# A change to a kernel

A Trainium2 kernel in Tile. Each change is traced through the code before it is run; then its result is given, and at the end why.

## The inputs

From the reference program:

~~~python
kernel_name = 'mk_adj_resnorm_d2_adj_512_36f99a'
def setup_inputs(seed: int = 0):
    np.random.seed(seed)
    _w = jnp.asarray
    def _rec_inputs():
        import jax
        import jax.numpy as jnp
        _gk = jax.random.key(seed)
        x = -0.0005207 + 1.001 * jax.random.normal(jax.random.fold_in(_gk, 1), (4096, 512), jnp.float32)
        _a = jax.random.bernoulli(jax.random.fold_in(_gk, 2), 0.000976562, (4096, 4096))
        adj = _a.astype(jnp.int32)
        return x, adj
    x, adj = _rec_inputs()
    def _L0_gnn_setup():
        import jax, jax.numpy as jnp
        import numpy as np
        N = 4096
        F_IN = 512
        F_OUT = 64
        HEADS = 8
        ALPHA = 0.2
        NEG_INF = -9000000000000000.0
        key = jax.random.key(seed)
        k1, k2, k3, k4 = jax.random.split(key, 4)
        x = jax.random.normal(k1, (N, F_IN), dtype=jnp.float32)
        adj = jax.random.randint(k2, (N, N), 0, 2, dtype=jnp.int32)
        limW = 1.414 * float(np.sqrt(6.0 / (F_IN + F_OUT)))
        lima = 1.414 * float(np.sqrt(6.0 / (2 * F_OUT + 1)))
        W = jax.random.uniform(k3, (HEADS, F_IN, F_OUT), minval=-limW, maxval=limW, dtype=jnp.float32)
        a = jax.random.uniform(k4, (HEADS, 2 * F_OUT), minval=-lima, maxval=lima, dtype=jnp.float32)
        return {'x': x, 'adj': adj, 'W': W, 'a': a}
    _L0_gnn_all = _L0_gnn_setup()
    _L0_gnn_in = {k: v for k, v in _L0_gnn_all.items() if k in ('W', 'a', )}
    del _L0_gnn_all
    def _L1_gnn_setup():
        import jax, jax.numpy as jnp
        import numpy as np
        N, D_IN, D_OUT = (8192, 512, 512)
        key = jax.random.key(seed)
        ks = jax.random.split(key, 8)
        scale_in = 1.0 / np.sqrt(D_IN)
        scale_cat = 1.0 / np.sqrt(2 * D_OUT)
        return {'x': jax.random.normal(ks[0], (N, D_IN), dtype=jnp.float32), 'adj': jax.random.randint(ks[1], (N, N), 0, 2, dtype=jnp.int32), 'W_self': jax.random.uniform(ks[2], (D_IN, D_OUT), jnp.float32, -scale_in, scale_in), 'b_self': jax.random.uniform(ks[3], (D_OUT,), jnp.float32, -scale_in, scale_in), 'W_nb': jax.random.uniform(ks[4], (D_IN, D_OUT), jnp.float32, -scale_in, scale_in), 'b_nb': jax.random.uniform(ks[5], (D_OUT,), jnp.float32, -scale_in, scale_in), 'W_comb': jax.random.uniform(ks[6], (2 * D_OUT, D_OUT), jnp.float32, -scale_cat, scale_cat), 'b_comb': jax.random.uniform(ks[7], (D_OUT,), jnp.float32, -scale_cat, scale_cat)}
    _L1_gnn_all = _L1_gnn_setup()
    _L1_gnn_in = {k: v for k, v in _L1_gnn_all.items() if k in ('W_self', 'b_self', 'W_nb', 'b_nb', 'W_comb', 'b_comb', )}
    del _L1_gnn_all
    return {
        "x": x,
        "adj": adj,
        "L0_gnn_W": _L0_gnn_in["W"],
        "L0_gnn_a": _L0_gnn_in["a"],
        "L1_gnn_W_self": _L1_gnn_in["W_self"],
        "L1_gnn_b_self": _L1_gnn_in["b_self"],
        "L1_gnn_W_nb": _L1_gnn_in["W_nb"],
        "L1_gnn_b_nb": _L1_gnn_in["b_nb"],
        "L1_gnn_W_comb": _L1_gnn_in["W_comb"],
        "L1_gnn_b_comb": _L1_gnn_in["b_comb"],
    }
~~~

## The kernel

This version passes the check below. Parts that the changes do not touch are left out, as marked.

~~~python
from contextlib import ExitStack
import concourse.bass as bass
import concourse.tile as tile
from concourse import mybir
from concourse.bass import ts
from concourse.masks import make_identity
from concourse._compat import with_exitstack
F32 = mybir.dt.float32
BF16 = mybir.dt.bfloat16
I8 = mybir.dt.int8
I32 = mybir.dt.int32
AF = mybir.ActivationFunctionType
OP = mybir.AluOpType
AX = mybir.AxisListType
PSUM = bass.MemoryType.PSUM
P = 128
SLOPE = 0.2
EPS = 1e-5
BIG = 1e30
U32 = mybir.dt.uint32
K0 = 3
KH = 2
KS = K0 + KH
KL = 16
KX = KL - K0
GA = 5
G = 4
FMAX = 30.0
SHIFT = 136 * 512
@with_exitstack
def kernel_body(
    ctx: ExitStack,
    tc: tile.TileContext,
    x: bass.AP,
    adj: bass.AP,
    w0: bass.AP,
    a0: bass.AP,
    w_self: bass.AP,
    b_self: bass.AP,
    w_nb: bass.AP,
    b_nb: bass.AP,
    w_comb: bass.AP,
    b_comb: bass.AP,
    out: bass.AP,
):
    nc = tc.nc
    flag_pool = ctx.enter_context(tc.tile_pool(name="flag", bufs=1))
    flag = flag_pool.tile([1, 1], I32, name="flag")
    listed_layers(tc, flag, x, adj, w0, a0, w_self, b_self, w_nb, b_nb, w_comb, b_comb, out)
    fl = nc.values_load(flag[0:1, 0:1])
    with tc.If(fl > 0):
        dense_layers(tc, x, adj, w0, a0, w_self, b_self, w_nb, b_nb, w_comb, b_comb, out)
@with_exitstack
def listed_layers(
    ctx: ExitStack,
    tc: tile.TileContext,
    flag: bass.AP,
    x: bass.AP,
    adj: bass.AP,
    w0: bass.AP,
    a0: bass.AP,
    w_self: bass.AP,
    b_self: bass.AP,
    w_nb: bass.AP,
    b_nb: bass.AP,
    w_comb: bass.AP,
    b_comb: bass.AP,
    out: bass.AP,
):
    nc = tc.nc
    N, FIN = x.shape
    H, _, D = w0.shape
    NB = N // P
# ... lines 74 to 87 stand in the diff
    t1 = tc.dram_tile([N + 2, HD], F32, name="t1")
    const = ctx.enter_context(tc.tile_pool(name="const", bufs=1))
    ps = ctx.enter_context(tc.tile_pool(name="ps", bufs=1, space=PSUM))
    small = ctx.enter_context(tc.tile_pool(name="small", bufs=3))
    ident = const.tile([P, P], F32, name="ident")
    make_identity(nc, ident)
    triu = const.tile([P, P], BF16, name="triu")
    nc.gpsimd.memset(triu, 1.0)
    nc.gpsimd.affine_select(
        out=triu, in_=triu, compare_op=OP.is_gt, fill=0.0, base=0, pattern=[[1, P]],
        channel_multiplier=-1,
    )
    iota = const.tile([P, KH * P + 1], F32, name="iota")
    nc.gpsimd.iota(
        iota, [[1, KH * P + 1]], base=0, channel_multiplier=0,
        allow_small_or_imprecise_dtypes=True,
    )
    pidx = const.tile([P, KH], F32, name="pidx")
    nc.gpsimd.iota(
        pidx, [[P, KH]], base=0, channel_multiplier=1, allow_small_or_imprecise_dtypes=True
    )
    scale = const.tile([P, 1], I32, name="scale")
    nc.gpsimd.iota(scale, [[0, 1]], base=0, channel_multiplier=1)
    nc.vector.tensor_scalar(scale, scale, SEG - 1, None, OP.bitwise_and)
    nc.vector.tensor_scalar(
        scale, scale, float(SHIFT // SC), float(1 << 23), OP.add, OP.mult
    )
    fold = const.tile([P, 2, 32], BF16, name="fold")
    nc.vector.memset(fold, 0.0)
    half = const.tile([P, RG], BF16, name="half")
    nc.vector.tensor_copy(half, scale.bitcast(F32).to_broadcast([P, RG]))
    for sign in (1, -1):
        nc.gpsimd.affine_select(
            out=half, in_=half, compare_op=OP.is_ge, fill=0.0,
# ... lines 122 to 124 left out
    for k in range(2):
        nc.vector.tensor_copy(fold[:, k, k * RG : (k + 1) * RG], half)
    cols = const.tile([P, SC], BF16, name="cols")
    nc.vector.memset(cols, 0.0)
    tmp_cm = tc.tile_pool(name="tmp", bufs=1)
    tmp = tmp_cm.__enter__()
    c_hi = tmp.tile([2, SC], F32, name="c_hi")
    nc.gpsimd.iota(
# ... lines 133 to 135 left out
    c_lo = tmp.tile([2, SC], F32, name="c_lo")
    nc.gpsimd.iota(
# ... lines 138 to 141 left out
    nc.vector.tensor_scalar(isnt, pidx[0:2, 0:1], -1.0, 1.0, OP.mult, OP.add)
    nc.vector.tensor_scalar(c_hi, c_hi, isnt, None, OP.mult)
    nc.vector.scalar_tensor_tensor(
        cols[0:2, :], c_lo, pidx[0:2, 0:1], c_hi, OP.mult, OP.add
    )
    two = const.tile([P, 32], BF16, name="two")
    nc.vector.memset(two, 0.0)
    nc.vector.memset(two[0:2, :], 1.0)
    ones = const.tile([3, P], BF16, name="ones")
    nc.vector.memset(ones, 1.0)
    onec = const.tile([P, 1], F32, name="onec")
    nc.vector.memset(onec, 1.0)
    mhalf = const.tile([P, 1], F32, name="mhalf")
    nc.vector.memset(mhalf, -0.5)
    eps = const.tile([P, 1], F32, name="eps")
    nc.vector.memset(eps, EPS)
    oner = const.tile([1, P], F32, name="oner")
    nc.vector.memset(oner, 1.0)
# ... lines 160 to 166 stand in the diff
        None, OP.add,
    )
    es = const.tile([P, NB, KH, EX], F32, name="es")
    idx = const.tile([P, NB, KS], U32, name="idx")
    deg = const.tile([P, NB], F32, name="deg")
# ... lines 172 to 209 stand in the diff
                bp, lhsT=bcol[:, d : d + 1], rhs=wc[:, d, :], start=(d == 0), stop=(d == FB - 1)
# ... lines 211 to 233 stand in the diff
            nc.gpsimd.tensor_tensor(xacc, xacc, xs[:, b, :], OP.add)
    def transposed(b, wp, tag="tp"):
        tp = ps.tile([P, FB, P], F32, name=tag, bufs=1)
        for c in range(FB):
            nc.tensor.transpose(tp[:, c, :], xs[:, b, ts(c, P)], ident)
# ... lines 239 to 260 stand in the diff
                pm[:, c : c + 1], lhsT=xacc[:, ts(c, P)], rhs=inv_n, start=True, stop=True
# ... lines 262 to 295 stand in the diff
                nc.tensor.matmul(
                    key[ts(t, 32), :],
                    lhsT=two if k == 0 else fold[:, k - 1, :],
                    rhs=cols if k == 0 else ab[t // 2][:, 2 * (t % 2) + k - 1, :],
# ... lines 300 to 339 stand in the diff
        nc.vector.scalar_tensor_tensor(
            L[:, :, 0:KL], nb, float(2 - SHIFT), va, OP.add, OP.mult
# ... lines 342 to 379 stand in the diff
            OP.is_equal,
        )
# ... lines 382 to 388 stand in the diff
        s = pool.tile([P, KH, P], F32, name="own", bufs=4)
        for k in range(KH):
            E = es[:, b, k, :]
            if scaled:
                nc.vector.tensor_scalar(
                    s[:, k, :], iota[:, 1 : P + 1], E[:, KX + 2 : KX + 3],
                    E[:, KX + 1 : KX + 2], OP.is_equal, OP.mult,
                )
            else:
                nc.vector.tensor_scalar(
                    s[:, k, :], iota[:, 1 : P + 1], E[:, KX + 2 : KX + 3], None, OP.is_equal
                )
        return s
    def gather(table, b, gp):
        g = gp.tile([P, KS, TW], F32, name="g")
        for k in range(KS):
            nc.gpsimd.indirect_dma_start(
                out=g[:, k, 0 : table.shape[1]],
                out_offset=None,
                in_=table[:, :],
                in_offset=bass.IndirectOffsetOnAxis(ap=idx[:, b, k : k + 1], axis=0),
            )
        return g
    G0, OWN, ST, E, DN, PR, Y, NM, MV, RS = ({} for _ in range(10))
    def a_owners(b, wp):
        OWN[b] = owners(b, wp)
    def a_owned(b, wp):
        tq = ps.tile([P, KH, P], F32, name="sm", bufs=2)
        for k in range(KH):
            nc.tensor.transpose(tq[:, k, :], OWN[b][:, k, :], ident)
# ... lines 419 to 425 stand in the diff
            lst[:, b, KL + 3 :].unsqueeze(1).to_broadcast([P, K0, H]), OP.add,
        )
        nc.vector.tensor_add(e[:, K0:KS, :], gw[:, K0:KS, :], es[:, b, :, KX + 3 :])
        nc.vector.scalar_tensor_tensor(e, e, SLOPE, e, OP.mult, OP.max)
        nc.scalar.activation(e, e, AF.Exp)
    def a_shared_sum(b):
        DN[b] = ps.tile([P, H], F32, name="sm", bufs=2)
        for k in range(KH):
            nc.tensor.matmul(
                DN[b], lhsT=OWN[b][:, k, :], rhs=E[b][:, K0 + k, :],
                start=(k == 0), stop=(k == KH - 1),
            )
    def a_sum(b, wp):
        pd = DN[b]
        dn = DN[b] = wp.tile([P, H], F32, name="dn", bufs=2)
        nc.vector.tensor_reduce(
            dn, E[b][:, 0:K0, :].rearrange("p k h -> p h k"), AX.X, OP.add
        )
        nc.vector.tensor_add(dn, dn, pd)
        nc.vector.reciprocal(dn, dn)
    def a_reach(b):
        PR[b] = ps.tile([P, KH, H], F32, name="sm", bufs=2)
        for k in range(KH):
            nc.tensor.matmul(
                PR[b][:, k, :], lhsT=ST[b][:, k, :], rhs=DN[b], start=True, stop=True
            )
    def a_normed(b):
        e = E[b]
        nc.vector.tensor_tensor(
            e[:, 0:K0, :], e[:, 0:K0, :], DN[b].unsqueeze(1).to_broadcast([P, K0, H]), OP.mult
# ... lines 456 to 462 stand in the diff
        )
    def a_x(b):
# ... lines 465 to 480 stand in the diff
        bs = small.tile([P, nc.vector.BN_STATS_DIM], F32, name="ln_bs")
        MV[b] = small.tile([P, nc.vector.BN_AGGR_DIM], F32, name="ln_mv")
        nc.vector.bn_stats(bs, y)
        nc.vector.bn_aggr(MV[b], bs)
        RS[b] = small.tile([P, 1], F32, name="ln_rs")
        nc.vector.tensor_scalar(RS[b], MV[b][:, 1:2], EPS, None, OP.add)
        nc.gpsimd.tensor_tensor(RS[b], RS[b], mhalf, OP.pow)
    def a_norm(b):
        nc.vector.tensor_scalar(
            xs[:, b, :], Y[b], MV[b][:, 0:1], RS[b], OP.subtract, OP.mult
        )
    def a_z(b, xT, wp):
        pz = ps.tile([P, HD], F32, name="pw", bufs=2)
        for c in range(FB):
            nc.tensor.matmul(
                pz, lhsT=xT[:, c, :], rhs=m2[:, c, :], start=(c == 0), stop=(c == FB - 1)
            )
# ... lines 498 to 513 stand in the diff
        nc.vector.tensor_add(Y[b], Y[b], g[:, 2, 0:HD])
    def g_self(b, xT, m1):
        NM[b] = ps.tile([P, HD], F32, name="pw" if b % 2 else "nm", bufs=2)
        for c in range(FB):
            nc.tensor.matmul(
                NM[b], lhsT=xT[:, c, :], rhs=m1[:, c, :], start=(c == 0), stop=False
            )
        nc.tensor.matmul(NM[b], lhsT=ones, rhs=b3, start=False, stop=False)
    def g_shared(b, g):
        for k in range(KH):
            nc.tensor.matmul(
                NM[b], lhsT=OWN[b][:, k, :], rhs=g[:, K0 + k, 0:HD],
                start=False, stop=(k == KH - 1),
            )
    def g_moments(b):
        y = Y[b]
        nc.vector.scalar_tensor_tensor(
            y, y, lst[:, b, KL + 1 : KL + 2], NM[b], OP.mult, OP.add
        )
        nc.vector.scalar_tensor_tensor(y, y, 0.0, xs[:, b, :], OP.max, OP.add)
        bs = small.tile([P, nc.vector.BN_STATS_DIM], F32, name="ln_bs")
        MV[b] = small.tile([P, nc.vector.BN_AGGR_DIM], F32, name="ln_mv")
        nc.vector.bn_stats(bs, y)
        nc.vector.bn_aggr(MV[b], bs)
        RS[b] = small.tile([P, 1], F32, name="ln_rs")
        nc.scalar.activation(RS[b], MV[b][:, 1:2], AF.Sqrt, bias=eps)
    def g_norm(b, wp):
        nc.vector.reciprocal(RS[b], RS[b])
        sh = small.tile([P, 1], F32, name="ln_sh")
        nc.vector.tensor_scalar(sh, MV[b][:, 0:1], RS[b], -1.0, OP.mult, OP.mult)
        yo = wp.tile([P, HD + 2 * H], F32, name="row", bufs=2)
        nc.scalar.activation(yo[:, 0:HD], Y[b], AF.Identity, bias=sh, scale=RS[b])
# ... lines 546 to 636 stand in the diff
            G0[i - 1 + GA] = gather(t0, i - 1 + GA, gp)
        if on(i - 1):
            xT = transposed(i - 1, wp)
        if on(i + 1):
            a_normed(i + 1)
            a_weigh(i + 1, slice(2, KS))
            a_x(i + 1)
        if on(i + 2):
            a_weights(i + 2, wp)
        if on(i - 1):
            a_z(i - 1, xT, wp)
        if on(i):
            a_norm(i)
        if on(i + 1):
            a_one(i + 1)
            a_weigh(i + 1, slice(0, 2))
# ... lines 653 to 661 stand in the diff
        if on(i + 1):
            a_shared(i + 1)
        if on(i + 2):
            a_reach(i + 2)
        if i == -2:
            continue
# ... lines 668 to 705 stand in the diff
            g_norm(b - 1, wp)
        if b < NB:
            if b + 2 < NB:
                OWN[b + 2] = owners(b + 2, wp, scaled=True)
            g_moments(b)
            if b + GA - 1 < NB:
                G1[b + GA - 1] = gather(t1, b + GA - 1, gp)
        if b == 4:
            pf = ps.tile([1, 2], F32, name="sm", bufs=2)
            nc.tensor.matmul(pf, lhsT=onec, rhs=bsum[:, 0:2], start=True, stop=True)
            fl = small.tile([1, 2], F32, name="fl", bufs=1)
            nc.vector.tensor_scalar(fl, pf, 0.0, None, OP.not_equal)
            nc.vector.tensor_add(flag, fl[:, 0:1], fl[:, 1:2])
@with_exitstack
def dense_layers(
    ctx: ExitStack,
    tc: tile.TileContext,
    x: bass.AP,
    adj: bass.AP,
    w0: bass.AP,
    a0: bass.AP,
    w_self: bass.AP,
    b_self: bass.AP,
    w_nb: bass.AP,
    b_nb: bass.AP,
    w_comb: bass.AP,
    b_comb: bass.AP,
    out: bass.AP,
):
    nc = tc.nc
    N, FIN = x.shape
    H, _, D = w0.shape
    NB = N // P
    FB = FIN // P
    JC = 1024
    NJ = N // JC
    JB = JC // P
    IG = 512
    NG = N // IG
    IB = IG // P
    D1 = D + 1
    HH = H // 2
    maskT_d = [
        [tc.dram_tile([P, JB, IG], I8, name=f"maskT_{c}_{g}") for g in range(NG)] for c in range(NJ)
    ]
    f2_d = [tc.dram_tile([H, JC], F32, name=f"f2_{c}") for c in range(NJ)]
    ab_d = [tc.dram_tile([2 * H, IG], F32, name=f"ab_{g}") for g in range(NG)]
    dg_d = tc.dram_tile([2 * NB, P], F32, name="dg")
    const = ctx.enter_context(tc.tile_pool(name="const", bufs=1))
    ident = const.tile([P, P], F32, name="ident")
    make_identity(nc, ident)
    identb = const.tile([P, P], BF16, name="identb")
    nc.vector.tensor_copy(identb, ident)
    eps = const.tile([P, 1], F32, name="eps")
    nc.vector.memset(eps, EPS)
    negbig = const.tile([P, 1], F32, name="negbig")
    nc.vector.memset(negbig, -BIG)
    neg1 = const.tile([P, 1], F32, name="neg1")
    nc.vector.memset(neg1, -1.0)
    part = const.tile([P, P], F32, name="part")
    nc.vector.memset(part, 1.0 / P)
    f1 = const.tile([P, NB, H], F32, name="f1")
    f2 = const.tile([P, NB, H], F32, name="f2")
    f2_08 = const.tile([P, NB, H], F32, name="f2_08")
    f2_02 = const.tile([P, NB, H], F32, name="f2_02")
    csum = const.tile([P, H, D1], F32, name="csum")
    def layer_norm(y, dst, small):
        st = small.tile([P, IB, nc.vector.BN_STATS_DIM], F32, name="ln_st")
        mv = small.tile([P, IB, nc.vector.BN_AGGR_DIM], F32, name="ln_mv")
        rs = small.tile([P, IB], F32, name="ln_rs")
# ... lines 776 to 784 left out
    with tc.tile_pool(name="wh", bufs=1) as whp:
        wh = whp.tile([P, NB, H, D1], F32, name="wh")
        nc.vector.memset(wh[:, :, :, D : D + 1], 1.0)
        with (
            tc.tile_pool(name="p0c", bufs=1) as p0c,
            tc.tile_pool(name="p0", bufs=3) as p0,
            tc.tile_pool(name="p0ps", bufs=2, space=PSUM) as ps,
            tc.tile_pool(name="p0cs", bufs=1, space=PSUM) as ps1,
        ):
            w_sb = p0c.tile([P, FB, H, D], F32, name="w_sb")
# ... lines 795 to 798 left out
            cs = [ps1.tile([P, HH * D1], F32, name=f"cs{k}") for k in range(2)]
            for b in range(NB):
                xb = p0.tile([P, FIN], F32, name="xb")
                nc.sync.dma_start(xb, x[ts(b, P), :])
                tp = ps.tile([P, FB, P], F32, name="tp")
                for c in range(FB):
                    nc.tensor.transpose(tp[:, c, :], xb[:, ts(c, P)], ident)
                xT = p0.tile([P, FB, P], F32, name="xT")
                nc.scalar.copy(xT, tp)
                pw = ps.tile([P, H, D], F32, name="pw")
                for c in range(FB):
                    nc.tensor.matmul(
                        pw, lhsT=xT[:, c, :], rhs=w_sb[:, c], start=(c == 0), stop=(c == FB - 1)
                    )
                nc.scalar.copy(wh[:, b, :, 0:D], pw)
                for k, f in ((0, f1), (1, f2)):
                    pr = p0.tile([P, H, D], F32, name="pr")
# ... lines 816 to 840 left out
        with (
            tc.tile_pool(name="p1c", bufs=1) as p1c,
            tc.tile_pool(name="p1b", bufs=2) as p1b,
            tc.tile_pool(name="p1", bufs=3) as p1,
            tc.tile_pool(name="p1ps", bufs=4, space=PSUM) as ps,
            tc.tile_pool(name="p1pt", bufs=2, space=PSUM) as pst,
        ):
            fm = p1c.tile([P, NB, H, NJ], F32, name="fm")
            dgc = p1c.tile([P, NB, NJ], F32, name="dgc")
            for c in range(NJ):
                f2b = p1b.tile([P, H, JC], F32, name="f2b")
                nc.scalar.dma_start(f2b, f2_d[c].partition_broadcast(P))
                for g in range(NG):
                    stage = p1b.tile([P, JB, IG], I8, name="stage")
                    for k in range(IB):
                        b = g * IB + k
                        at = p1.tile([P, JC], I32, name="at", bufs=4)
# ... lines 858 to 862 left out
                        jk = p1.tile([P, JC], BF16, name="jk")
# ... lines 864 to 866 left out
                        tp = ps.tile([P, JB, P], BF16, name="tpm")
# ... lines 868 to 880 left out
            dg = p1c.tile([P, NB], F32, name="dg_c")
# ... lines 882 to 910 left out
        with (
            tc.tile_pool(name="p2m", bufs=6) as pm,
            tc.tile_pool(name="p2b", bufs=2) as pb,
            tc.tile_pool(name="p2e", bufs=5) as pe,
            tc.tile_pool(name="p2s", bufs=2) as sm,
            tc.tile_pool(name="p2ps", bufs=3, space=PSUM) as ps,
            tc.tile_pool(name="p2pt", bufs=2, space=PSUM) as pst,
# ... lines 918 to 966 left out
    with (
        tc.tile_pool(name="p3w", bufs=1) as pw,
        tc.tile_pool(name="p3m", bufs=2) as pm,
        tc.tile_pool(name="p3", bufs=2) as p3,
        tc.tile_pool(name="p3a", bufs=1, space=PSUM) as psa,
        tc.tile_pool(name="p3ps", bufs=2, space=PSUM) as ps,
    ):
# ... lines 974 to 977 left out
        wc = pw.tile([P, 2 * FB, FIN], F32, name="wc")
        nc.scalar.dma_start(wc, w_comb.rearrange("(c p) o -> p c o", p=P))
        bc = pw.tile([P, FIN], F32, name="bc")
# ... lines 981 to 988 left out
        for g in range(NG):
# ... lines 990 to 997 left out
            for c in range(NJ):
                mu = pm.tile([P, JB, IG], I8, name="mu")
                nc.sync.dma_start(mu, maskT_d[c][g])
                mf = pm.tile([P, JB, IG], F32, name="mf")
# ... lines 1002 to 1016 left out
            xT = p3.tile([P, FB, IG], F32, name="x1T", bufs=1)
            for f in range(FB):
                tp = ps.tile([P, IB, P], F32, name="mm")
# ... lines 1020 to 1066 left out
def kernel(**inputs):
# ... lines 1068 to 1074 left out
    for name in _INS:
        a = _np.ascontiguousarray(inputs[name])
        arrays[f"in_{name}_dram"] = a
        args.append(nc.dram_tensor(f"in_{name}_dram", a.shape, _mybir.dt.from_np(a.dtype), kind="ExternalInput").ap())
    for i, (shape, dtype) in enumerate(_OUTS):
        dt = _mybir.dt.from_np(_np.dtype(dtype))
        args.append(nc.dram_tensor(f"out_{i}_dram", shape, dt, kind="ExternalOutput").ap())
# ... lines 1082 to 1086 left out
~~~

## The check

Each version is built for the chip and then run in the instruction-level simulator with its race detector on. The run must end, and the outputs must be finite and agree with the reference within bounds. A version can fail by a data race, a semaphore race, a deadlock, NaN or inf, wrong values, a read of memory that it has not written, or a refusal by the build. The simulator fills memory that was never written with NaN and refuses most reads of bytes that still belong to an earlier tile. Tile gives a tile its slot at its first write; tiles of one tag take their slots in the order in which the code first writes them, while other ready work may be reordered; a deadlock over slots is found when the kernel is built. The race detector takes semaphore waits and drains, with what follows from them, as order. Queue order serves between TensorE's matmuls and transposes, except in the row-tile case below; on another engine it does not order a compute instruction's write after an earlier compute instruction's read, whatever the distance. It also counts as data races, when nothing orders them, two engines on one PSUM bank and 32-partition quadrant, reads included; two matmuls from different row tiles of one tiling mode into one bank and quadrant; and two Pool instructions in which different Q7 cores both read or both write the same 16 partitions, the cores being counted from each operand's start partition. A wait on an engine's compute instruction covers its earlier compute instructions. Most reads of SBUF or PSUM bytes last written under another tensor's name are refused, padding included.

## Change 1, to the kernel above

~~~diff
--- before.py
+++ after.py
@@ -74,14 +74,15 @@
     FB = FIN // P
     HD = H * D
     HH = HD // 2
-    HW = HH + H
-    TW = HD + H
+    FW = H + HD + H
+    HW = FW // 2
+    TW = H + HD
     SEG = 8
     SC = N // SEG
     RG = P // SEG
     NG = P // RG
     NH = 2
-    LW = NB - 2 * G
+    XL = 8
     NC = 32
     EX = KX + 2 + 1 + H
     t0 = tc.dram_tile([N + 2, TW], F32, name="t0")
@@ -160,7 +161,7 @@
     inv_n = const.tile([P, 1], F32, name="inv_n")
     nc.vector.memset(inv_n, 1.0 / N)
     xs = const.tile([P, NB, FIN], F32, name="xs")
-    fmax = const.tile([P, NB], F32, name="fmax")
+    fmax = const.tile([P, NB, 1], F32, name="fmax")
     lst = const.tile([P, NB, KL + 2 + 1 + H], F32, name="lst")
     nc.vector.tensor_scalar(
         lst[:, :, KL + 2 : KL + 3], pidx[:, 0:1].unsqueeze(1).to_broadcast([P, NB, 1]), 1.0,
@@ -172,38 +173,59 @@
     end = const.tile([P, NB], F32, name="end")
     asum = const.tile([P, NB, NH], F32, name="asum")
     m2 = const.tile([P, FB, HD], F32, name="m2")
+    m1 = const.tile([P, FB, HD], F32, name="m1")
     b3 = const.tile([3, HD], BF16, name="b3")
     brow = const.tile([1, HD], F32, name="brow")
     tmp_cm.__exit__(None, None, None)
-    def pads(xa):
-        pad = xa.tile([1, TW], F32, name="pad")
-        nc.vector.memset(pad[:, 0:HD], 0.0)
-        nc.vector.memset(pad[:, HD:TW], -BIG)
-        nc.scalar.dma_start(t0[0:1, :], pad)
-        nc.scalar.dma_start(t1[0:1, :], pad[:, 0:HD])
-        nc.scalar.dma_start(t1[1:2, :], pad[:, 0:HD])
+    def pads(wp):
+        pad = wp.tile([P, FW], F32, name="row", bufs=2)
+        nc.vector.memset(pad[0:1, 0:H], -BIG)
+        nc.vector.memset(pad[0:1, H:FW], 0.0)
+        nc.scalar.dma_start(t0[0:1, :], pad[0:1, 0:TW])
+        nc.scalar.dma_start(t1[0:1, :], pad[0:1, H:TW])
+        nc.scalar.dma_start(t1[1:2, :], pad[0:1, H:TW])
     def load_fold(k, w, fp):
         wr = fp.tile([P, FB, HD], F32, name="wr")
-        nc.scalar.dma_start(wr, w.rearrange("(c p) o -> p c o", p=P))
+        nc.sync.dma_start(wr, w.rearrange("(c p) o -> p c o", p=P))
         wc = fp.tile([P, FB, HD], F32, name="wc")
-        nc.scalar.dma_start(
+        nc.sync.dma_start(
             wc, w_comb[k * HD : (k + 1) * HD, :].rearrange("(c p) o -> p c o", p=P)
         )
-        bcol = fp.tile([P, FB], F32, name="bcol")
+        return wr, wc
+    def load_bias(k, wp):
+        bcol = wp.tile([P, FB], F32, name="bcol", bufs=1)
         with nc.allow_non_contiguous_dma(reason="a vector of 512"):
             nc.scalar.dma_start(bcol, (b_self, b_nb)[k].rearrange("(c p) -> p c", p=P))
-        return wr, wc, bcol
-    def split_bias(fp):
-        bc = fp.tile([1, HD], F32, name="bc")
+        return bcol
+    def split_bias(wp):
+        bc = wp.tile([P, HD], F32, name="y", bufs=2)[0:1, :]
         nc.scalar.dma_start(bc, b_comb.rearrange("(a o) -> a o", a=1))
         nc.vector.tensor_add(brow, brow, bc)
-        bb = fp.tile([1, 3, HD], BF16, name="bb")
         for k in range(3):
-            nc.vector.tensor_copy(bb[:, k, :], brow)
-            nc.vector.tensor_sub(brow, brow, bb[:, k, :])
-            nc.scalar.dma_start(b3[k : k + 1, :], bb[:, k, :])
-    def fold_weights(k, loaded, m, fp):
-        wr, wc, bcol = loaded
+            bb = wp.tile([P, KH * P], F32, name="own", bufs=4)[0:1, :].bitcast(BF16)
+            nc.vector.tensor_copy(bb, brow)
+            nc.vector.tensor_sub(brow, brow, bb)
+            nc.scalar.dma_start(b3[k : k + 1, :], bb)
+    def fold_weights(k, loaded, bcol, m, wp, last=None):
+        wr, wc = loaded
+        def turned(c):
+            tp = ps.tile([P, FB, P], F32, name="nm", bufs=2)
+            for d in range(FB):
+                nc.tensor.transpose(tp[:, d, :], wr[:, c, ts(d, P)], ident)
+            t = wp.tile([P, FB, P], F32, name="xT", bufs=2)
+            nc.scalar.copy(t, tp)
+            return t
+        wT = turned(0)
+        for c in range(FB):
+            nxt = turned(c + 1) if c + 1 < FB else last and last()
+            mp = ps.tile([P, HD], F32, name="pw", bufs=2)
+            for d in range(FB):
+                nc.tensor.matmul(
+                    mp, lhsT=wT[:, d, :], rhs=wc[:, d, :], start=(d == 0), stop=(d == FB - 1)
+                )
+            nc.scalar.copy(m[:, c, :], mp)
+            wT = nxt
+            yield
         bp = ps.tile([1, HD], F32, name="nm", bufs=2)
         for d in range(FB):
             nc.tensor.matmul(
@@ -211,23 +233,8 @@
             )
         if k == 0:
             nc.vector.tensor_add(brow, brow, bp)
-            split_bias(fp)
         else:
-            nc.scalar.copy(brow, bp)
-        wT = fp.tile([P, FB, HD], F32, name="wT")
-        for d in range(FB):
-            tp = ps.tile([P, FB, P], F32, name="nm", bufs=2)
-            for c in range(FB):
-                nc.tensor.transpose(tp[:, c, :], wr[:, c, ts(d, P)], ident)
-            nc.scalar.copy(wT[:, d, :], tp.rearrange("p c i -> p (c i)"))
-        for c in range(FB):
-            mp = ps.tile([P, HD], F32, name="pw", bufs=2)
-            for d in range(FB):
-                nc.tensor.matmul(
-                    mp, lhsT=wT[:, d, ts(c, P)], rhs=wc[:, d, :],
-                    start=(d == 0), stop=(d == FB - 1),
-                )
-            nc.scalar.copy(m[:, c, :], mp)
+            nc.vector.tensor_copy(brow, bp)
     def load_x(b, xacc):
         if b < NB:
             nc.sync.dma_start(xs[:, b, :], x[ts(b, P), :])
@@ -239,22 +246,20 @@
         t = wp.tile([P, FB, P], F32, name="xT", bufs=2)
         nc.scalar.copy(t, tp)
         return t
-    def node_block(b, xT, w_sb, wp):
-        wh = wp.tile([P, HD + 2 * H], F32, name="row", bufs=2)
-        for k in range(2):
-            pw = ps.tile([P, HW], F32, name="pw", bufs=2)
-            for c in range(FB):
-                nc.tensor.matmul(
-                    pw, lhsT=xT[:, c, :], rhs=w_sb[:, c, k, :], start=(c == 0), stop=(c == FB - 1)
-                )
-            nc.scalar.copy(wh[:, k * HH : (k + 1) * HH], pw[:, 0:HH])
-            nc.vector.tensor_copy(wh[:, HD + k * H : HD + (k + 1) * H], pw[:, HH:HW])
-        nc.scalar.dma_start(t0[2 + b * P : 2 + (b + 1) * P, :], wh[:, 0:TW])
-        nc.vector.tensor_copy(lst[:, b, KL + 3 :], wh[:, TW : TW + H])
+    def node_half(b, k, xT, w_sb, row):
+        pw = ps.tile([P, HW], F32, name="pw", bufs=2)
+        for c in range(FB):
+            nc.tensor.matmul(
+                pw, lhsT=xT[:, c, :], rhs=w_sb[:, c, k * HW : (k + 1) * HW],
+                start=(c == 0), stop=(c == FB - 1),
+            )
+        nc.vector.tensor_copy(row[:, k * HW : (k + 1) * HW], pw)
+    def node_rest(b, row):
+        nc.vector.tensor_copy(lst[:, b, KL + 3 :], row[:, TW:FW])
         nc.vector.tensor_reduce(
-            fmax[:, b : b + 1], wh[:, HD : HD + 2 * H], AX.X, OP.max, apply_absolute_value=True
-        )
-    def mean_row(w_sb, xacc, xa):
+            fmax[:, b, 0:1], row[:, 0:H], AX.X, OP.max, apply_absolute_value=True
+        )
+    def mean_row(w_sb, xacc, wp):
         pm = ps.tile([P, FB], F32, name="sm", bufs=2)
         for c in range(FB):
             nc.tensor.matmul(
@@ -262,34 +267,42 @@
             )
         xm = small.tile([P, FB], F32, name="xm", bufs=1)
         nc.vector.tensor_copy(xm, pm)
-        mr = xa.tile([1, TW], F32, name="mr")
+        mr = wp.tile([P, HD], F32, name="y", bufs=2)
+        mf = small.tile([1, H], F32, name="mf", bufs=1)
         for k in range(2):
             pq = ps.tile([1, HW], F32, name="sm", bufs=2)
             for c in range(FB):
                 nc.tensor.matmul(
-                    pq, lhsT=xm[:, c : c + 1], rhs=w_sb[:, c, k, :],
+                    pq, lhsT=xm[:, c : c + 1], rhs=w_sb[:, c, k * HW : (k + 1) * HW],
                     start=(c == 0), stop=(c == FB - 1),
                 )
-            nc.vector.tensor_copy(mr[:, k * HH : (k + 1) * HH], pq[:, 0:HH])
+            nc.vector.tensor_copy(
+                mr[0:1, k * HH : (k + 1) * HH], pq[:, (1 - k) * H : (1 - k) * H + HH]
+            )
             if k == 0:
-                nc.vector.tensor_copy(mr[:, HD:TW], pq[:, HH:HW])
-        nc.scalar.dma_start(t0[1:2, :], mr)
+                nc.vector.tensor_copy(mf, pq[:, 0:H])
+        nc.scalar.dma_start(t0[1:2, 0:H], mf)
+        nc.scalar.dma_start(t0[1:2, H:TW], mr[0:1, :])
     loads, masks, keys, kks = {}, {}, {}, {}
     def load_adj(b, ap):
         if b < NB:
             for h in range(NH):
-                at = loads[b, h] = ap.tile([P, NG // NH, SC], I32, name="at", bufs=3)
+                at = loads[b, h] = ap.tile([P, NG // NH, SC], I32, name="at", bufs=4)
                 r = b * P + h * (P // NH)
                 nc.sync.dma_start(
                     at, adj[r : r + P // NH, :].rearrange("(j r) (s c) -> (r s) j c", r=RG, s=SEG)
                 )
     def mask_adj(b, h, ap):
+        if b == NB:
+            return
         ab = masks[b, h] = ap.tile([P, NG // NH, SC], BF16, name="ab", bufs=3)
         nc.scalar.activation(
             ab, loads.pop((b, h)), AF.Relu, accum_out=asum[:, b, h : h + 1]
         )
-    def fold_adj(b, ap):
-        key = keys[b] = ps.tile([P, SC], F32, name="key", bufs=1)
+    def fold_adj(b, dp):
+        key = keys[b] = ps.tile(
+            [P, SC], F32, name=("key", "nm")[b % 2], bufs=(1, 2)[b % 2]
+        )
         ab = [masks.pop((b, h)) for h in range(NH)]
         for k in range(3):
             for t in range(P // 32):
@@ -300,40 +313,39 @@
                     start=(k == 0), stop=(k == 2), tile_position=(0, 32 * t),
                 )
         if b % G == 0:
-            kks[b // G] = ap.tile([P, G, 3, NC], F32, name="kk", bufs=2)
+            kks[b // G] = dp.tile([P, G, 3, NC], F32, name="kk", bufs=2)
     def max_keys(b):
         kk = kks[b // G][:, b % G, 0, :]
         key = keys.pop(b)
         for q in range(4):
             nc.vector.max(kk[:, q * 8 : (q + 1) * 8], key[:, ts(q, P)])
-    def decode(b0, ap):
+    def decode(b0, dp, wp):
         bs = slice(b0, b0 + G)
         kk = kks.pop(b0 // G)
         for k in range(2):
-            top = ap.tile([P, G, NC], I32, name="top", bufs=1)
+            top = dp.tile([P, G, NC], I32, name="top", bufs=1)
             nc.vector.tensor_scalar(
                 top, kk[:, :, k, :].bitcast(I32), -(1 << 23), None, OP.bitwise_and
             )
             nc.vector.tensor_sub(kk[:, :, k + 1, :], kk[:, :, k, :], top.bitcast(F32))
-        yield
         kf = kk.rearrange("p g a c -> p (g a c)")
-        ki = ap.tile([P, G * 3 * NC], I32, name="ki", bufs=1)
+        ki = dp.tile([P, G * 3 * NC], I32, name="ki", bufs=1)
         nc.vector.tensor_copy(ki, kf)
         nc.vector.tensor_scalar(ki, ki, SC - 1, None, OP.bitwise_and)
-        ke = ap.tile([P, G * 3 * NC], I32, name="ke", bufs=1)
+        ke = dp.tile([P, G * 3 * NC], I32, name="ke", bufs=1)
         nc.vector.tensor_scalar(ke, kf.bitcast(I32), 23, None, OP.logical_shift_right)
-        kj = ap.tile([P, G, 3 * NC], F32, name="kj", bufs=1)
+        kj = dp.tile([P, G, 3 * NC], F32, name="kj", bufs=1)
         nc.vector.scalar_tensor_tensor(
             kj.rearrange("p g c -> p (g c)"), ke, float(SC), ki, OP.mult, OP.add
         )
         yield
-        nb = ap.tile([P, G, KL], F32, name="nb", bufs=1)
+        nb = dp.tile([P, G, KL], F32, name="nb", bufs=1)
         for g in range(G):
             nc.vector.max(nb[:, g, 0:8], kj[:, g, :])
             nc.vector.match_replace(kj[:, g, :], nb[:, g, 0:8], kj[:, g, :], 0.0)
             nc.vector.max(nb[:, g, 8:16], kj[:, g, :])
         yield
-        va = ap.tile([P, G, KL], F32, name="va", bufs=1)
+        va = dp.tile([P, G, KL], F32, name="va", bufs=1)
         nc.vector.tensor_scalar(va, nb, float(SHIFT), None, OP.is_ge)
         nc.vector.tensor_reduce(deg[:, bs], va, AX.X, OP.add)
         L = lst[:, bs, :]
@@ -342,38 +354,39 @@
         )
         nc.vector.tensor_scalar(L[:, :, 0:1], L[:, :, 0:1], 1.0, None, OP.max)
         nc.vector.tensor_scalar(idx[:, bs, 0:K0], L[:, :, 0:K0], float(N + 1), None, OP.min)
-        nx = ap.tile([P, G], BF16, name="nx", bufs=1)
+        nx = dp.tile([P, G], BF16, name="nx", bufs=1)
         nc.vector.tensor_scalar(nx, deg[:, bs], float(K0), 0.0, OP.subtract, OP.max)
+        yield
         po = ps.tile([P, G], F32, name="sm", bufs=2)
         nc.tensor.matmul(po, lhsT=triu, rhs=nx, start=True, stop=True)
         nc.vector.tensor_copy(L[:, :, KL], po)
         nc.vector.tensor_add(end[:, bs], L[:, :, KL], nx)
-        dg = ap.tile([P, G], F32, name="dg", bufs=1)
+        dg = dp.tile([P, G], F32, name="dg", bufs=1)
         nc.vector.tensor_scalar(dg, deg[:, bs], 1.0, None, OP.max)
         nc.vector.reciprocal(L[:, :, KL + 1], dg)
+        sts = []
+        for b in range(b0, b0 + G):
+            lt = wp.tile([P, KH * P], F32, name="st", bufs=2)
+            nc.vector.tensor_scalar(lt, iota[:, 0 : KH * P], end[:, b : b + 1], None, OP.is_lt)
+            st = wp.tile([P, KH * P], F32, name="own", bufs=4)
+            nc.vector.scalar_tensor_tensor(
+                st, iota[:, 0 : KH * P], lst[:, b, KL : KL + 1], lt, OP.is_ge, OP.mult
+            )
+            sts.append(st)
         yield
         pe = ps.tile([P, G, KH, EX], F32, name="sm", bufs=2)
         for g in range(G):
-            b = b0 + g
-            lt = ap.tile([P, KH * P], F32, name="lt", bufs=1)
-            nc.vector.tensor_scalar(lt, iota[:, 0 : KH * P], end[:, b : b + 1], None, OP.is_lt)
-            st = ap.tile([P, KH * P], F32, name="st", bufs=2)
-            nc.vector.scalar_tensor_tensor(
-                st, iota[:, 0 : KH * P], lst[:, b, KL : KL + 1], lt, OP.is_ge, OP.mult
-            )
             for k in range(KH):
                 nc.tensor.matmul(
-                    pe[:, g, k, :], lhsT=st[:, ts(k, P)], rhs=lst[:, b, K0:],
+                    pe[:, g, k, :], lhsT=sts[g][:, ts(k, P)], rhs=lst[:, b0 + g, K0:],
                     start=True, stop=True,
                 )
-            if g % 2:
-                yield
         nc.vector.tensor_copy(es[:, bs], pe)
-        kx = ap.tile([P, G, KH], F32, name="kx", bufs=1)
+        kx = dp.tile([P, G, KH], F32, name="kx", bufs=1)
         nc.vector.tensor_tensor(
             kx, pidx.unsqueeze(1).to_broadcast([P, G, KH]), es[:, bs, :, KX], OP.subtract
         )
-        jk = ap.tile([P, G * KH, KX], F32, name="jk", bufs=1)
+        jk = dp.tile([P, G * KH, KX], F32, name="jk", bufs=1)
         nc.vector.tensor_tensor(
             jk, iota[:, 0:KX].unsqueeze(1).to_broadcast([P, G * KH, KX]),
             kx.rearrange("p g k -> p (g k)").unsqueeze(2).to_broadcast([P, G * KH, KX]),
@@ -382,7 +395,7 @@
         nc.vector.tensor_mul(
             jk, jk, es[:, bs].rearrange("p g k c -> p (g k) c")[:, :, 0:KX]
         )
-        jx = ap.tile([P, G, KH], F32, name="jx", bufs=1)
+        jx = dp.tile([P, G, KH], F32, name="jx", bufs=1)
         nc.vector.tensor_reduce(jx.rearrange("p g k -> p (g k)"), jk, AX.X, OP.add)
         nc.vector.tensor_scalar(idx[:, bs, K0:KS], jx, float(N + 1), None, OP.min)
     def owners(b, pool, scaled=False):
@@ -419,7 +432,7 @@
         ST[b] = wp.tile([P, KH, P], F32, name="st", bufs=2)
         nc.scalar.copy(ST[b], tq)
     def a_weights(b, wp):
-        gw = G0[b][:, :, HD:TW]
+        gw = G0[b][:, :, 0:H]
         e = E[b] = wp.tile([P, KS, H], F32, name="e", bufs=3)
         nc.vector.tensor_tensor(
             e[:, 0:K0, :], gw[:, 0:K0, :],
@@ -456,7 +469,7 @@
         )
         nc.vector.tensor_mul(e[:, K0:KS, :], e[:, K0:KS, :], PR[b])
     def a_weigh(b, sl):
-        gv = G0[b][:, sl, 0:HD].rearrange("p k (h d) -> p k h d", h=H)
+        gv = G0[b][:, sl, H:TW].rearrange("p k (h d) -> p k h d", h=H)
         nc.vector.tensor_tensor(
             gv, gv, E[b][:, sl].unsqueeze(3).to_broadcast([P, sl.stop - sl.start, H, D]),
             OP.mult,
@@ -465,16 +478,16 @@
         NM[b] = ps.tile([P, HD], F32, name="nm", bufs=2)
         nc.tensor.matmul(NM[b], lhsT=ident, rhs=xs[:, b, :], start=True, stop=False)
     def a_one(b):
-        nc.tensor.matmul(NM[b], lhsT=ident, rhs=G0[b][:, 2, 0:HD], start=False, stop=False)
+        nc.tensor.matmul(NM[b], lhsT=ident, rhs=G0[b][:, 2, H:TW], start=False, stop=False)
     def a_shared(b):
         for k in range(KH):
             nc.tensor.matmul(
-                NM[b], lhsT=OWN[b][:, k, :], rhs=G0[b][:, K0 + k, 0:HD],
+                NM[b], lhsT=OWN[b][:, k, :], rhs=G0[b][:, K0 + k, H:TW],
                 start=False, stop=(k == KH - 1),
             )
     def a_two(b, wp):
         Y[b] = wp.tile([P, HD], F32, name="y", bufs=2)
-        nc.vector.tensor_add(Y[b], G0[b][:, 0, 0:HD], G0[b][:, 1, 0:HD])
+        nc.vector.tensor_add(Y[b], G0[b][:, 0, H:TW], G0[b][:, 1, H:TW])
     def a_moments(b):
         y = Y[b]
         nc.vector.tensor_add(y, y, NM[b])
@@ -498,16 +511,6 @@
         z = wp.tile([P, HD + 2 * H], F32, name="row", bufs=2)
         nc.scalar.copy(z[:, 0:HD], pz)
         nc.scalar.dma_start(t1[2 + b * P : 2 + (b + 1) * P, :], z[:, 0:HD])
-    def gather(table, b, gp):
-        g = gp.tile([P, KS, TW], F32, name="g")
-        for k in range(KS):
-            nc.gpsimd.indirect_dma_start(
-                out=g[:, k, 0 : table.shape[1]],
-                out_offset=None,
-                in_=table[:, :],
-                in_offset=bass.IndirectOffsetOnAxis(ap=idx[:, b, k : k + 1], axis=0),
-            )
-        return g
     def g_adds(b, g, wp):
         Y[b] = wp.tile([P, HD], F32, name="y", bufs=2)
         nc.vector.tensor_add(Y[b], g[:, 0, 0:HD], g[:, 1, 0:HD])
@@ -546,91 +549,100 @@
         nc.sync.dma_start(out[ts(b, P), :], yo[:, 0:HD])
     ctx.enter_context(tc.manual_schedule())
     wp = ctx.enter_context(tc.tile_pool(name="work", bufs=1))
+    dp = ctx.enter_context(tc.tile_pool(name="decode", bufs=1, side="right"))
     ap_cm = tc.tile_pool(name="lists", bufs=1, side="right")
     ap = ap_cm.__enter__()
-    xa_cm = tc.tile_pool(name="xa", bufs=1)
-    xa = xa_cm.__enter__()
+    xa = ctx.enter_context(tc.tile_pool(name="xa", bufs=1))
     xacc = xa.tile([P, FIN], F32, name="xacc")
     nc.gpsimd.memset(xacc, 0.0)
-    w_sb = xa.tile([P, FB, 2, HW], F32, name="w_sb")
+    w_sb = xa.tile([P, FB, FW], F32, name="w_sb")
     with tc.tile_pool(name="wa", bufs=1) as wa:
         arow = wa.tile([1, H, 2, D], F32, name="arow")
         nc.scalar.dma_start(arow, a0.rearrange("h (k d) -> h k d", k=2).unsqueeze(0))
         for h in range(H):
-            nc.sync.dma_start(
-                w_sb[:, :, h // 4, (h % 4) * D : (h % 4 + 1) * D],
-                w0[h].rearrange("(c p) o -> p c o", p=P),
+            nc.scalar.dma_start(
+                w_sb[:, :, H + h * D : H + (h + 1) * D], w0[h].rearrange("(c p) o -> p c o", p=P)
             )
         loaded = load_fold(1, w_nb, wa)
-        for b in range(2):
-            load_x(b, xacc)
+        load_x(0, xacc)
+        load_x(1, xacc)
         load_adj(0, ap)
         load_x(2, xacc)
         load_x(3, xacc)
         load_adj(1, ap)
-        load_x(4, xacc)
-        load_x(5, xacc)
-        pads(xa)
+        for b in range(4, XL):
+            load_x(b, xacc)
+        bcol = load_bias(1, wp)
+        pads(wp)
+        av = []
         for k in range(2):
-            av = ps.tile([P, H, D], F32, name="nm", bufs=2)
-            nc.tensor.matmul(av, lhsT=oner, rhs=arow[:, :, 1 - k, :], start=True, stop=True)
-            for c in range(FB):
-                pr = wa.tile([P, 2, HH], F32, name="pr", bufs=2)
-                nc.vector.tensor_mul(
-                    pr, w_sb[:, c, :, 0:HH], av.rearrange("p (a h) d -> p a (h d)", a=2)
-                )
-                nc.vector.tensor_reduce(
-                    w_sb[:, c, k, HH:HW], pr.rearrange("p a (h d) -> p (a h) d", d=D), AX.X,
-                    OP.add,
-                )
-        fold_weights(1, loaded, m2, wa)
-    for h in range(NH):
-        mask_adj(0, h, ap)
-    asked, done = 1, 0
-    xT = transposed(0, wp)
+            av.append(ps.tile([P, H, D], F32, name=("key", "sm")[k], bufs=(1, 2)[k]))
+            nc.tensor.matmul(av[k], lhsT=oner, rhs=arow[:, :, 1 - k, :], start=True, stop=True)
+        for a in range(2):
+            for k in range(2):
+                for c in range(FB):
+                    pr = wa.tile([P, H // 2, D], F32, name="pr", bufs=2)
+                    cs = slice(H + a * HH, H + (a + 1) * HH)
+                    nc.vector.tensor_mul(
+                        pr, w_sb[:, c, cs].rearrange("p (h d) -> p h d", d=D),
+                        av[k][:, a * 4 : a * 4 + 4, :],
+                    )
+                    f = k * TW + a * 4
+                    nc.vector.tensor_reduce(w_sb[:, c, f : f + 4], pr, AX.X, OP.add)
+        last = {}
+        def first():
+            last["xT"] = transposed(0, wp)
+        pieces = fold_weights(1, loaded, bcol, m2, wp, first)
+        for c in range(FB):
+            next(pieces)
+            if c >= 2:
+                mask_adj(0, c - 2, ap)
+        next(pieces, None)
+    fp = ctx.enter_context(tc.tile_pool(name="fold", bufs=1))
+    xT = last["xT"]
+    row, lists = None, []
     for b in range(NB):
-        load_x(b + 6, xacc)
+        load_x(b + XL, xacc)
+        load_adj(b + 2, ap)
+        if b == NB - 2:
+            loaded = load_fold(0, w_self, fp)
+            bcol = load_bias(0, wp)
+        for p in lists:
+            next(p, None)
+        mask_adj(b + 1, 0, ap)
         nxt = transposed(b + 1, wp) if b + 1 < NB else None
-        upto = LW * (b + 1) // NB
-        if upto > done:
-            fold_adj(done, ap)
-            load_adj(done + 2, ap)
-            mask_adj(asked, 0, ap)
-        node_block(b, xT, w_sb, wp)
+        if b > 0:
+            nc.scalar.dma_start(t0[2 + (b - 1) * P : 2 + b * P, :], row[:, 0:TW])
+        mask_adj(b + 1, 1, ap)
+        row = wp.tile([P, FW], F32, name="row", bufs=2)
+        node_half(b, 0, xT, w_sb, row)
+        fold_adj(b, dp)
+        max_keys(b)
+        node_half(b, 1, xT, w_sb, row)
+        node_rest(b, row)
         xT = nxt
-        if upto > done:
-            mask_adj(asked, 1, ap)
-            asked += 1
-            max_keys(done)
-            done += 1
-            if done % G == 0:
-                for _ in decode(done - G, ap):
-                    pass
-        if b == NB - 3:
-            mean_row(w_sb, xacc, xa)
-    xa_cm.__exit__(None, None, None)
-    gp = ctx.enter_context(tc.tile_pool(name="gat", bufs=GA))
+        if b % G == G - 1:
+            lists = [*lists[-1:], decode(b + 1 - G, dp, wp)]
+        if b == NB - 4:
+            mean_row(w_sb, xacc, wp)
+    nc.scalar.dma_start(t0[2 + (NB - 1) * P : 2 + NB * P, :], row[:, 0:TW])
+    ap_cm.__exit__(None, None, None)
+    gp = ctx.enter_context(tc.tile_pool(name="gat", bufs=GA, side="right"))
     for b in range(GA - 1):
         G0[b] = gather(t0, b, gp)
-    def next_list():
-        b = counters["done"]
-        fold_adj(b, ap)
-        load_adj(b + 2, ap)
-        if counters["asked"] < NB:
-            for h in range(NH):
-                mask_adj(counters["asked"], h, ap)
-            counters["asked"] += 1
-        max_keys(b)
-        counters["done"] += 1
-    counters = {"done": done, "asked": asked}
-    for _ in range(G):
-        next_list()
-    for _ in decode(LW, ap):
+    pieces = fold_weights(0, loaded, bcol, m1, wp)
+    for k in range(3):
+        for p in lists:
+            next(p, None)
+        next(pieces)
+    for p in pieces:
         pass
-    pieces = iter(())
+    split_bias(wp)
+    for b in range(2):
+        a_owners(b, wp)
+    def on(b):
+        return 0 <= b < NB
     for i in range(-2, NB + 2):
-        def on(b):
-            return 0 <= b < NB
         if on(i):
             a_moments(i)
         if i >= 0 and on(i - 1 + GA):
@@ -653,9 +665,7 @@
             a_two(i + 1, wp)
         if on(i + 2):
             if i == -2:
-                a_owners(0, wp)
                 a_owned(0, wp)
-                a_owners(1, wp)
                 a_owned(1, wp)
             a_shared_sum(i + 2)
             a_sum(i + 2, wp)
@@ -668,38 +678,33 @@
         if on(i + 3):
             a_owners(i + 3, wp)
             a_owned(i + 3, wp)
-        if 0 <= i and i % 2 == 0 and counters["done"] < NB:
-            next_list()
-            if counters["done"] == NB:
-                pieces = decode(NB - G, ap)
-        elif i >= 0:
-            next(pieces, None)
-        if i == 18:
-            ap_cm.__exit__(None, None, None)
-            mp = ctx.enter_context(tc.tile_pool(name="m1", bufs=1, side="right"))
-            m1 = mp.tile([P, FB, HD], F32, name="m1")
-            fp_cm = tc.tile_pool(name="fold1", bufs=1, side="right")
-            fp = fp_cm.__enter__()
-            loaded = load_fold(0, w_self, fp)
+        if i >= 0:
+            for p in lists:
+                next(p, None)
+        if i >= NB - 1 and i - NB + 1 < 2:
+            g_self(i - NB + 1, transposed(i - NB + 1, wp, "key"), m1)
     G1 = {b: gather(t1, b, gp) for b in range(GA - 1)}
     for b in range(2):
         OWN[b] = owners(b, wp, scaled=True)
-    fold_weights(0, loaded, m1, fp)
-    xT = transposed(0, wp)
-    fp_cm.__exit__(None, None, None)
-    bad = small.tile([P, 2, NB], F32, name="bad", bufs=1)
+    xT = transposed(2, wp)
+    bad = small.tile([P, 3, NB], F32, name="bad", bufs=1)
     bsum = small.tile([P, 4], F32, name="bsum", bufs=1)
-    nc.vector.tensor_scalar(bad[:, 0, :], end, float(KH * P), None, OP.is_gt)
-    nc.vector.tensor_scalar(bad[:, 1, :], fmax, FMAX, None, OP.is_gt)
+    nc.vector.tensor_reduce(
+        bad[:, 0, :], lst[:, :, KL + 3 :], AX.X, OP.max, apply_absolute_value=True
+    )
+    nc.vector.tensor_scalar(bad[:, 0, :], bad[:, 0, :], FMAX, None, OP.is_gt)
+    nc.vector.tensor_scalar(bad[:, 1, :], fmax[:, :, 0], FMAX, None, OP.is_gt)
+    nc.vector.tensor_scalar(bad[:, 2, :], end, float(KH * P), None, OP.is_gt)
     nc.vector.tensor_reduce(bsum[:, 0:1], bad.rearrange("p a b -> p (a b)"), AX.X, OP.add)
     nc.vector.tensor_reduce(bsum[:, 2:3], asum.rearrange("p a b -> p (a b)"), AX.X, OP.add)
     nc.vector.tensor_reduce(bsum[:, 3:4], deg, AX.X, OP.add)
     nc.vector.tensor_sub(bsum[:, 1:2], bsum[:, 2:3], bsum[:, 3:4])
     for b in range(NB + 1):
+        if b + 2 < NB:
+            nxt = transposed(b + 3, wp, "key" if b % 2 else "tp") if b + 3 < NB else None
+            g_self(b + 2, xT, m1)
+            xT = nxt
         if b < NB:
-            nxt = transposed(b + 1, wp, "key" if b % 2 else "tp") if b + 1 < NB else None
-            g_self(b, xT, m1)
-            xT = nxt
             g_shared(b, G1[b])
             g_adds(b, G1[b], wp)
         if b > 0:
~~~

### Trace

1. The hunks in order.
   - Sizes: `FW` = 8+512+8 = 528, `HW` = 264, `TW` = 520. The row layout becomes score | features | score. `XL` = 8.
   - `fmax` gains a dimension, and `m1` moves to `const`.
   - `pads`, `split_bias` and `fold_weights` borrow the `wp` tags `row`, `y`, `own`, `xT`. `fold_weights` becomes a generator.
   - `node_block` is split into `node_half` and `node_rest`. `mean_row` uses `y` and `mf`.
   - `at` gets 4 slots. `fold_adj` alternates PSUM tags `key` and `nm`.
   - `decode` moves to `dp`. Its yields change, and it borrows `own` (4 slots) and `st` (2 slots) from `wp`.
   - Gathered slices shift by `H`. The duplicate `gather` goes.
   - The driver loops are rewritten, with `lists` holding decode generators. `g_self` for blocks 0 and 1 runs early. `bad` has 3 rows.

2. Layout. For `k=0`, `pq[:, 8:264]` is features 0 to 255. For `k=1`, `pq[:, 0:256]` is columns 264 to 519, features 256 to 511. The score columns are `f = k * TW + a * 4`: 0, 4, 520, 524. With `arow[:, :, 1 - k, :]`, columns 0:8 hold the table score and 520:528 the own score. `a_weights` reads `G0[b][:, :, 0:H]`, and `node_rest` reads `row[:, TW:FW]`. These agree.

3. Padding. `pad[0:1, 0:H]` is -BIG and the rest is 0. `t0` row 0 takes 520 columns, and `t1` rows 0 and 1 take the 512 zeros of `H:TW`. Each byte is written before its DMA.

4. `split_bias`. An `own` tile is 256 fp32 = 1024 bytes, so the bf16 view of partition 0 is `[1, 512]`, matching `brow`. `bc` is filled by DMA before the add. The three `bb` tiles end with their DMAs into `b3`. Closed.

5. PSUM. Tags `key` 1, `nm` 2, `pw` 2, `sm` 2, `tp` 1 make 8 banks. `av` is 512 fp32, one bank each. `HW` = 264 fits one bank.

6. First fold. `turned(0)` and `turned(1)` hold both `xT` slots, and each product frees one before the next trip. At `c=3`, `last()` makes block 0's `xT`, which leaves this set intact. Closed.

7. Mask slots, trip b=0. `ab` has 3 slots, holding (0,0), (0,1), (1,0). `mask_adj(1, 1)` needs one freed by `fold_adj(0)` on TensorE. That fold follows `node_half(0, 0)`, whose `xT` was copied earlier on ScalarE. It waits for nothing behind the blocked activation, so no cycle. With `b == NB` the mask returns early.

8. Decode parts. The yields come after `kj`, after `nb`, after `nx`, and after `sts`. That makes five parts: part 4 builds four `own` tiles, and part 5 reads them in `lhsT=sts[g][:, ts(k, P)]`. `decode(0)` is appended at the end of b=3. Trips 4 to 7 run parts 1 to 4, and trip 8 runs part 5. Nothing else takes `own` in between, so four slots suffice there. `kk` has 2 slots: group 1's is made at b=4, after part 1 of group 0 has been issued. Closed.

9. The last group. `decode(28)` is appended at the end of b=31 and has had no step by then. `for k in range(3)` advances `decode(24)` through part 5 and `decode(28)` through parts 1, 2 and 3. The generator now stands just before the `po` matmul and `sts`. The next step comes from `if i >= 0: for p in lists: next(p, None)`, so part 4 runs at the end of i=0 and part 5 at the end of i=1.

10. Which `own` tiles live at the end of i=0? `OWN[0]` and `OWN[1]` come before the loop, `OWN[2]` from `a_owners(i + 3)` at i=-1, and `OWN[3]` at i=0, just before the decode step.
   - `OWN[0]` had its last read in `a_shared(0)` at i=-1, and `OWN[1]` in `a_shared(1)` at i=0.
   - `OWN[2]` is still to be read by `a_shared(2)` at i=1.
   - `OWN[3]` is still to be read by `a_shared_sum(3)` at i=1 and `a_shared(3)` at i=2.

   Two of the four slots are held.

11. Part 4 asks for four more: `st = wp.tile([P, KH * P], F32, name="own", bufs=4)` for b = 28 to 31, all kept in `sts` until part 5. Tiles 28 and 29 take the two free slots. Tile 30's first write, the VectorE `scalar_tensor_tensor`, has to wait for `OWN[2]` to be released.

12. Can `a_shared(2)` run while VectorE stands there? It is a matmul with `rhs=G0[b][:, K0 + k, H:TW]`, and those rows are first scaled by `a_weigh(2, slice(2, KS))`, a VectorE `tensor_tensor` issued at i=1. That follows `a_normed(2)`, also on VectorE at i=1. Both stand behind tile 30's write in program order, and `ctx.enter_context(tc.manual_schedule())` is in force, which by its name keeps the written order. The Trainium skill's page "PSUM — Partial Sum Buffer" states that VectorE's queue is strict FIFO. So VectorE waits for TensorE's read of `OWN[2]`, and TensorE waits for VectorE's scaling. This is a cycle.

13. Could another slot come free? Tiles 28 and 29 are read only in part 5, at the end of i=1. `OWN[3]` is released at i=2. None helps. Tag `st` is tight as well: `ST[3]`, written at i=0 by `a_owned(3)`, is read by `a_reach(3)` at i=1, so the `lt` tiles have one free slot. If slots rotate strictly, the second `lt` blocks even earlier; if any free slot serves, the `lt` tiles pass one at a time. The `own` count fails under either rule.

14. Would reordering save it? If VectorE's i=1 work could move ahead of tile 30, `a_shared(2)` would free its slot. That would need a scheduler free to hoist it, which `manual_schedule` argues against. This is the one doubt.

15. Remaining places.
   - `g_self(0)` at i=31 takes `nm` after `a_moments(31)` has read block 31's sum. `g_self(1)` at i=32 takes `pw` after `a_z(31)`.
   - In the final loop `g_self(4)` at b=2 needs block 0's bank, read by `g_moments(0)` at b=0.
   - `m1` is filled before i=-2, and `b3` before the first `g_self`.
   - `bad[:, 0, :]` is written before its in-place compare.

   None of these fails.

16. Weighing. Layout, padding, PSUM and the early self products hold. The last group's part 4 needs four `own` slots while `OWN[2]` and `OWN[3]` hold two, and their readers depend on later VectorE work. This is set by program order, not timing, and slot deadlocks are found at the build, ahead of any value. The forecast is a deadlock.

Verdict before the run: it deadlocks (chance of passing: 8 in 100).

### Result

The version deadlocked.

~~~text
DeadlockException: Deadlock detected!
Tile own_2773 (needed by I-2774, InstTensorScalarPtr from kernel.py::372) is waiting for a slot of tag 'own' (without tag= or offset=, a tile's tag is its name) of pool 'work' (bufs=4); all of that tag's slots are held by own_2689, own_2748, own_2765, own_2769.
If the tiles on a line above must be live at the same time, raise bufs= for their tag or give some of them another tag.
  line 1087, in kernel: with _tile.TileContext(nc) as tc:
~~~

## Trying a fix

Steps 9 to 12 found this fault. Tile `own_2773` is tile 30 of part 4; the holders `own_2689` and `own_2748` are `OWN[2]` and `OWN[3]`, and `own_2765` and `own_2769` are tiles 28 and 29. A repair must finish part 5 of `decode(28)` before any `a_owners`, within four slots.

~~~diff
--- before.py
+++ after.py
@@ -632,8 +632,8 @@
         G0[b] = gather(t0, b, gp)
     pieces = fold_weights(0, loaded, bcol, m1, wp)
-    for k in range(3):
+    for k in range(5):
         for p in lists:
             next(p, None)
-        next(pieces)
+        next(pieces, None)
     for p in pieces:
         pass
~~~

Five steps run `decode(28)` whole. `decode(24)` reads its four `own` tiles at k=0, part 4 takes the slots at k=3, and part 5 reads them at k=4, before `split_bias` and `a_owners`. `fold_weights` yields four times, so the fifth step ends it and needs the default `None`. No tile or space is added; `sm` keeps two slots. The attention loop then never holds more than three `own` tiles. The remaining risk is a fault hidden behind the deadlock. Chance of passing: 85 in 100.

The patched version passed the check.

The pass confirms that running `decode(28)` to its end before the first `a_owners` removes the deadlock, and no second fault was hidden behind it; the patched version was not run on a chip. The patch cures the fault. It gives up the overlap of parts 4 and 5 with trips i=0 and i=1, and leaves the `if i >= 0` stepping and `for p in pieces` with nothing to do. "A repair must finish part 5 of `decode(28)` before any `a_owners`" is too strong: the `sts` tiles could take a tag of their own in `dp`, if space allows, which no run tested.

## Why change 1 failed

The rule is that all tiles of one tag in a pool share its slots, and a slot is freed only after its tile's last access; here `manual_schedule` keeps VectorE's instructions in the written order. Before the change, `decode` wrote `st` in the pool `ap`, away from `own`, and read each tile in the same pass of its loop, so no resume point kept four. The build stops while ordering instructions, so no program exists.

The trace in hindsight. The forecast of a deadlock was right, by the real cause. Steps 9 to 12 decided it, and they hold: three parts done before the loop, part 4 at the end of i=0, two slots held, the third `st` write blocked.

Step 12 rested on the name `manual_schedule` for the kept order, and step 14 left hoisting open; the deadlock settles that no reordering freed a slot. Step 13 left two slot rules open for tag `st`. The blocked tile is of tag `own`, with two `sts` tiles before it, so likely the `lt` writes got through and any free `st` slot served. Step 15 named no second fault, and the pass of the patched version agrees with it.

To carry over. When a resumable generator borrows a rotating tag from a shared pool, count at each resume point how many tiles of that tag are live, above all for the last group. Then check that the reader which frees a slot does not need work written later on the blocked engine.
